# A change to a kernel

A Trainium2 kernel in raw Bass. Each change is traced through the code before it is run; then its result is given, and at the end why.

## The inputs

The reference program's inputs, by name, type and shape:

~~~text
L0_attn_x: float32 [8, 256, 128]
L0_attn_Wqkv: float32 [128, 384]
L0_attn_bqkv: float32 [384]
L0_attn_Wout: float32 [128, 128]
L0_attn_bout: float32 [128]
L0_attn_omega: float32 [2, 16, 8, 32]
L0_attn_quad_nodes: float32 [2]
L0_attn_quad_weights: float32 [2]
L0_ffn_wqkv: float32 [2, 128, 1536]
L0_ffn_q_scale: float32 [2, 64]
L0_ffn_k_scale: float32 [2, 64]
L0_ffn_wo: float32 [2, 512, 128]
L0_ffn_ln_g: float32 [2, 128]
L0_ffn_ln_b: float32 [2, 128]
L0_ffn_w1: float32 [2, 128, 682]
L0_ffn_b1: float32 [2, 682]
L0_ffn_w2: float32 [2, 341, 128]
L0_ffn_b2: float32 [2, 128]
~~~

## The kernel

This version passes the check below. Parts that the changes do not touch are left out, as marked.

~~~python
from contextlib import ExitStack
import concourse.bass as bass
import numpy as np
from concourse import mybir
P = 128
F32 = mybir.dt.float32
BF16 = mybir.dt.bfloat16
ALU = mybir.AluOpType
ACT = mybir.ActivationFunctionType
AXX = mybir.AxisListType.X
BATCH, SEQ, CH = 8, 256, 128
TILES = BATCH * SEQ // P
UPS = SEQ // P
DEPTH = 2
A_HEADS, A_DIM, A_M, A_R = 16, 8, 32, 2
A_FEAT = A_R * A_M
PAIRS = A_HEADS // 2
GROUPS = 2
GH = A_HEADS // GROUPS
GROWS = GH * A_DIM + GH
CLIP = 20.0
HEADS, DIM, WIN = 8, 64, 64
INNER = HEADS * DIM
HP = HEADS // 2
QK_SCALE = 8.0
KEYS = 2 * WIN
VCOL = DIM + 1
MASKED = -1e30
HID = CH * 4 * 2 // 3
HCH = -(-HID // P)
HLAST = HID - (HCH - 1) * P
EPS = 1e-5
def shape_constants():
    half = np.arange(0, DIM, 2, dtype=np.float32)
# ... lines 35 to 38 left out
    power = (t - SEQ // 2) / np.float32(WIN // 2)
    scale = base[None, :] ** power[:, None]
    cos, sin = np.cos(freqs), np.sin(freqs)
    cos, sin = np.concatenate([cos, cos], 1), np.concatenate([-sin, sin], 1)
    scale = np.concatenate([scale, scale], 1)
# ... lines 44 to 61 left out
def build(nc, x, Wqkv, bqkv, Wout, bout, omega, nodes, weights, wqkv, q_scale, k_scale, wo, ln_g, ln_b,
          w1, b1, w2, b2, c_rot_cos, c_rot_sin, c_masks, c_ident, c_causal, c_owner, c_node, out):
    with ExitStack() as ctx:
        def sb(name, shape, dt=F32):
            return ctx.enter_context(nc.sbuf_tensor(name, shape, dt))
        def sem(name):
            return ctx.enter_context(nc.semaphore(name))
        x1 = sb("x1", [P, TILES, CH])
        xc = sb("xc", [P, TILES, CH])
        ident = sb("ident", [P, P])
# ... lines 72 to 90 left out
        power = sb("power", [P, 4])
# ... lines 92 to 112 left out
        b_wqkv = sb("b_wqkv", [P, 3 * INNER])
        b_wo = sb("b_wo", [P, HP, CH])
        qk_scale = sb("qk_scale", [P, 2, DIM])
        t_cos = sb("t_cos", [P, UPS, 2, DIM])
        t_sin = sb("t_sin", [P, UPS, 2, DIM])
        hT = sb("hT", [P, WIN + SEQ + 1])
        b_x = sb("b_x", [P, CH])
        b_sq = sb("b_sq", [P, 2 * INNER])
        b_ss = sb("b_ss", [P, 2 * HEADS])
        b_rn = sb("b_rn", [P, 2 * HEADS])
        b_qkn = sb("b_qkn", [P, 2 * INNER])
        b_ra = sb("b_ra", [P, 2 * INNER])
        b_rb = sb("b_rb", [P, 2 * INNER])
        b_qT = sb("b_qT", [P, HP, P])
        b_kz = sb("b_kz", [P, HP, 2, WIN + SEQ])
        b_v = sb("b_v", [P, 2, 2, HEADS, VCOL])
        b_mx = sb("b_mx", [P, HEADS])
        b_p = sb("b_p", [P, HEADS, KEYS])
        b_pT = sb("b_pT", [P, HEADS, P])
        b_rs = sb("b_rs", [P, HEADS])
        b_o = sb("b_o", [P, HEADS, DIM])
        b_oT = sb("b_oT", [P, HP, P])
# ... lines 135 to 140 left out
        c_x = sb("c_x", [P, UPS, CH])
# ... lines 142 to 153 left out
        wide = [ctx.enter_context(nc.psum_tensor(f"wide{i}", [P, 1024], F32)) for i in range(3)]
        bank = [ctx.enter_context(nc.psum_tensor(f"bank{i}", [P, 512], F32)) for i in range(2)]
# ... lines 156 to 200 left out
        xc_ready = sem("xc_ready")
        tables_dve = sem("tables_dve")
        tables_ready = sem("tables_ready")
        b_ss_ready = sem("b_ss_ready")
        b_rn_ready = sem("b_rn_ready")
        rot_a = sem("rot_a")
        mx_ready = sem("mx_ready")
        rs_ready = sem("rs_ready")
        bx_ready = sem("bx_ready")
        hT_ps = sem("hT_ps")
        hT_sb = sem("hT_sb")
        qk_ps = sem("qk_ps")
        sq_sb = sem("sq_sb")
        v_ps = sem("v_ps")
        v_sb = sem("v_sb")
        qkn_ready = sem("qkn_ready")
        rot_b = sem("rot_b")
        rot_ready = sem("rot_ready")
        qkT_ps = sem("qkT_ps")
        qT_sb = sem("qT_sb")
        kz_sb = sem("kz_sb")
        s_ps = sem("s_ps")
        p_in = sem("p_in")
        p_exp = sem("p_exp")
        pT_ps = sem("pT_ps")
        pT_sb = sem("pT_sb")
# ... lines 227 to 234 left out
        cx_ready = sem("cx_ready")
# ... lines 236 to 249 left out
        CONST_LOADS = 15
        ATTN_LOADS = 4
        FFN_LOADS = 13
        TABLE_OPS = 3 * UPS
        STEPS_B = TILES
        STEPS_C = BATCH
        block = ctx.enter_context(nc.Block())
        def xt(buf, b, u=0, n=1):
            return buf[:, bass.ds(b * UPS + u, n), :]
        def flat(t):
            return t.rearrange("p a c -> p (a c)")
        def one(buf, b, u):
            return flat(xt(buf, b, u))
# ... lines 263 to 311 left out
        ZEROED = 7
        SET = UPS * GROUPS + 5
        @block.gpsimd
        def _(pool):
            G = nc.gpsimd
# ... lines 317 to 324 left out
            G.memset(b_v[:], 1.0).then_inc(zeroed, 1)
            G.memset(power[:, 0:1], -0.5).then_inc(zeroed, 1)
            G.memset(power[:, 1:2], 0.5).then_inc(zeroed, 1)
            G.memset(power[:, 2:3], EPS).then_inc(zeroed, 1)
            G.memset(power[:, 3:4], 0.0).then_inc(zeroed, 1)
            pool.wait_ge(zeroed, ZEROED + SET)
            def inverse_root(out, x):
                shape = list(out.shape)
                G.tensor_tensor(x, x, power[:, 2:3].broadcast_to(shape), ALU.add)
                pool.drain()
                return G.tensor_tensor(out, x, power[:, 0:1].broadcast_to(shape), ALU.pow)
            def inverse_norm(out, x):
                G.tensor_tensor(out, x, power[:, 0:1].broadcast_to(list(out.shape)), ALU.pow)
                pool.drain()
                return G.tensor_scalar(out, out, 1e12, None, ALU.min)
            pool.wait_ge(root_in, 1)
            G.tensor_tensor(quad_t[:, 4], quad_t[:, 3], power[:, 1:2].broadcast_to([P, A_R]),
                            ALU.pow).then_inc(root_ready, 1)
            def a_rstds(i, g):
                pool.wait_ge(a_var[i], g + 1)
                inverse_root(rstd[:, i], st2[:, i, :, 1]).then_inc(a_rstd[i], 1)
            def a_head_norms(g):
                pool.wait_ge(a_ss_ready, g + 1)
                inverse_norm(a_rn[:], a_ss[:]).then_inc(a_rn_ready, 1)
            def a_step(g, more):
                if more:
                    a_rstds(0, g + 1)
                    a_head_norms(g + 1)
                a_rstds(1, g)
                a_rstds(2, g)
# ... lines 355 to 359 left out
            with pool.Fori(0, DEPTH) as l:
                pool.wait_ge(attn_w_loaded, (l + 1) * (ATTN_LOADS * 16))
                pool.wait_ge(const_loaded, CONST_LOADS * 16)
                pool.wait_ge(xc_ready, l * STEPS_C + 1)
                for u in range(UPS):
                    G.tensor_tensor(t_cos[:, u], rot_cos[:, u], qk_scale[:], ALU.mult).then_inc(tables_ready, 1)
                    for half in range(2):
                        here = slice(half * DIM // 2, (half + 1) * DIM // 2)
                        there = slice((1 - half) * DIM // 2, (2 - half) * DIM // 2)
                        G.tensor_tensor(t_sin[:, u, :, here], rot_sin[:, u, :, here],
                                        qk_scale[:, :, there], ALU.mult).then_inc(tables_ready, 1)
                def taken(b, u):
                    G.tensor_copy(b_x[:], one(xc, b, u)).then_inc(bx_ready, 1)
                def turned(m, u):
                    pool.wait_ge(b_ss_ready, m + 1)
                    inverse_norm(b_rn[:], b_ss[:]).then_inc(b_rn_ready, 1)
                    pool.wait_ge(qkn_ready, m + 1)
                    src = b_qkn[:].rearrange("p (a h b d) -> p a h b d", a=2, h=HEADS, b=2)
                    dst = b_rb[:].rearrange("p (a h b d) -> p a h b d", a=2, h=HEADS, b=2)
                    for half in range(2):
                        sin = t_sin[:, u, :, half * DIM // 2:(half + 1) * DIM // 2]
                        sin = sin.unsqueeze(2).broadcast_to([P, 2, HEADS, DIM // 2])
                        G.tensor_tensor(dst[:, :, :, half, :], src[:, :, :, 1 - half, :], sin,
                                        ALU.mult).then_inc(rot_b, 1)
                m0 = l * STEPS_B
                taken(0, 0)
                pool.wait_ge(tables_ready, (l + 1) * TABLE_OPS)
                turned(m0, 0)
                with pool.Fori(0, BATCH - 1) as b:
                    taken(b, 1)
                    turned(m0 + b * UPS + 1, 1)
                    pool.wait_ge(xc_ready, l * STEPS_C + b + 2)
                    taken(b + 1, 0)
                    turned(m0 + b * UPS + 2, 0)
                taken(BATCH - 1, 1)
                turned(m0 + TILES - 1, 1)
                pool.wait_ge(rot_ready, (l + 1) * STEPS_B)
                def stream_out(b):
                    if isinstance(b, int):
                        ins = G.tensor_tensor(c_x[:], xt(xc, b, 0, UPS),
                                              power[:, 3:4].unsqueeze(2).broadcast_to([P, UPS, CH]), ALU.add)
                    else:
                        ins = G.tensor_copy(c_x[:], xt(xc, b, 0, UPS))
                    ins.then_inc(cx_ready, 1)
                def stream_biased(m):
                    pool.wait_ge(cx_ready, m + 1)
                    G.tensor_tensor(c_xb[:], c_x[:], c_b2[:].unsqueeze(1).broadcast_to([P, UPS, CH]),
                                    ALU.add).then_inc(xb_ready, 1)
                def rstds(m):
                    pool.wait_ge(c_var, m + 1)
                    inverse_root(c_rstd[:], c_st2[:, :, 1]).then_inc(c_rstd_ready, 1)
                m1 = l * STEPS_C
                pool.wait_ge(attn_added, l * STEPS_B + UPS)
                stream_out(0)
                pool.wait_ge(ffn_w_loaded, (l + 1) * (FFN_LOADS * 16))
                stream_biased(m1)
                rstds(m1)
                with pool.Fori(0, BATCH - 1) as b:
                    pool.wait_ge(attn_added, l * STEPS_B + b * UPS + 2 * UPS)
                    pool.wait_ge(fT_ps, m1 + b + 1)
                    pool.wait_ge(xb_ready, m1 + b + 1)
# ... lines 421 to 428 left out
        def _(act):
            def copy(dst, src):
                return nc.scalar.activation(dst, src, ACT.Copy)
# ... lines 432 to 453 left out
            def a_step(g, more):
                for k in range(PAIRS + 1):
                    if k < PAIRS:
                        a_pair_exp(g, k)
                    if k == 2 and more:
                        a_front1(g + 1)
                    if k >= 1:
                        a_pair_off(g, k - 1)
                    if k == 5 and more:
                        a_front2(g + 1)
                if more:
                    a_front3(g + 1)
                act.wait_ge(av_done, g + 1)
                copy(a_oT[:], wide[2][0:GROWS].rearrange("p (g c) -> p g c", c=512)[:, :, 0:SEQ]).then_inc(aoT_sb, 1)
                act.wait_ge(ao2_ps, g + 1)
                copy(a_oT2[:], bank[1][:, 0:SEQ]).then_inc(ao2_sb, 1)
            a_front1(0)
            a_front2(0)
            a_front3(0)
            act.wait_ge(prep_done, 1)
            with act.Fori(0, BATCH - 1) as g:
                a_step(g, True)
            a_step(BATCH - 1, False)
            with act.Fori(0, DEPTH) as l:
                def b_front1(m, u):
                    act.wait_ge(hT_ps, m + 1)
                    at = WIN + u * P
                    copy(hT[0:64, at:at + P], bank[1][0:64, 0:P]).then_inc(hT_sb, 1)
                    copy(hT[64:P, at + 1:at + 1 + P], bank[1][64:P, 0:P]).then_inc(hT_sb, 1)
                def b_front2(m, u):
                    act.wait_ge(qk_ps, m + 1)
                    nc.scalar.activation(b_sq[:], wide[1][:], ACT.Square).then_inc(sq_sb, 1)
                def b_front3(m, u):
                    act.wait_ge(v_ps, m + 1)
                    copy(b_v[:, u, :, :, 0:DIM],
                         wide[2][:].rearrange("p (w h d) -> p w h d", w=2, h=HEADS)).then_inc(v_sb, 1)
                def b_front4(m, u):
                    act.wait_ge(qkT_ps, m + 1)
                    copy(b_qT[:], wide[1][:, 0:512].rearrange("p (k t) -> p k t", t=P)).then_inc(qT_sb, 1)
                def b_step(m, u, more):
                    if more:
                        b_front1(m + 1, 1 - u)
                        b_front2(m + 1, 1 - u)
                    act.wait_ge(p_in, m + 1)
                    nc.scalar.activation(b_p[:], b_p[:], ACT.Exp).then_inc(p_exp, 1)
                    if more:
                        b_front3(m + 1, 1 - u)
                    act.wait_ge(pT_ps, m + 1)
                    copy(b_pT[:], wide[0][:].rearrange("p (h t) -> p h t", t=P)).then_inc(pT_sb, 1)
                    act.wait_ge(oT_ps, m + 1)
                    copy(b_oT[:], bank[0][:].rearrange("p (k t) -> p k t", t=P)).then_inc(oT_sb, 1)
                    if more:
                        b_front4(m + 1, 1 - u)
                m0 = l * STEPS_B
                for front in (b_front1, b_front2, b_front3, b_front4):
                    front(m0, 0)
                with act.Fori(0, BATCH - 1) as b:
                    for u in range(UPS):
                        b_step(m0 + b * UPS + u, u, True)
                b_step(m0 + TILES - 2, 0, True)
                b_step(m0 + TILES - 1, 1, False)
                def c_front1(m):
                    act.wait_ge(fT_ps, m + 1)
                    copy(hT[0:64, WIN:WIN + SEQ], bank[0][0:64, 0:SEQ]).then_inc(fT_sb, 1)
                    copy(hT[64:P, WIN + 1:WIN + 1 + SEQ], bank[0][64:P, 0:SEQ]).then_inc(fT_sb, 1)
                def c_front2(m):
                    act.wait_ge(fhnT_ps, m + 1)
                    nc.scalar.activation(c_hT[:], bank[0][:, 0:SEQ], ACT.Identity, bias=c_lb[:],
                                         scale=c_lg[:]).then_inc(fhnT_sb, 1)
                def c_step(m, more):
                    if more:
                        c_front1(m + 1)
                    act.wait_ge(w1_ps, m + 1)
                    for c in range(HCH):
                        last = nc.scalar.activation(c_gelu[:, c], wide[1][:, c * SEQ:(c + 1) * SEQ], ACT.Gelu,
# ... lines 529 to 540 left out
        def _(dve):
            V = nc.vector
            def mult(out, a, b):
                return V.tensor_tensor(out, a, b, ALU.mult)
# ... lines 545 to 625 left out
            def a_step(g, more):
                for k in range(PAIRS + 1):
                    if k < PAIRS:
                        a_pair_clip(g, k)
                    if k == 0 and more:
                        a_front1(g + 1)
                    if k == 1 and more:
                        a_front1b(g + 1)
                    if k >= 1:
                        a_pair_diag(g, k - 1)
                    if k == 3 and more:
                        a_front2(g + 1)
                    if k == 4 and more:
                        a_front3(g + 1)
                if more:
                    a_front3b(g + 1)
                dve.wait_ge(av_done, g + 1)
                if more:
                    a_front4(g + 1)
                dve.wait_ge(ao_ps, g + 1)
                o_v = bank[1][:, 0:UPS * GROUPS * GROWS].rearrange("p (a c) -> p a c", c=GROWS)
                V.tensor_scalar(a_den[:, 0].rearrange("p (a h) -> p a h", h=GH), o_v[:, :, GH * A_DIM:GROWS],
                                1e-6, None, ALU.max).then_inc(den_ready, 1)
                dve.wait_ge(den_ready, g * 2 + 1)
                V.reciprocal(a_den[:, 1], a_den[:, 0]).then_inc(den_ready, 1)
                dve.wait_ge(den_ready, g * 2 + 2)
                mult(a_o[:].rearrange("p u (g h d) -> p (u g) h d", g=GROUPS, d=A_DIM),
                     o_v[:, :, 0:GH * A_DIM].rearrange("p a (h d) -> p a h d", d=A_DIM),
                     a_den[:, 1].rearrange("p (a h) -> p a h", h=GH).unsqueeze(3)
                     .broadcast_to([P, UPS * GROUPS, GH, A_DIM])).then_inc(ao_ready, 1)
                dve.wait_ge(ay_ps, g + 1)
                V.tensor_tensor(a_y[:], bank[1][:, 0:SEQ].rearrange("p (u c) -> p u c", u=UPS),
                                a_bout[:].unsqueeze(1).broadcast_to([P, UPS, CH]), ALU.add)
                stats([a_y[:, u] for u in range(UPS)], st6[:, 1], st2[:, 1]).then_inc(a_var[1], 1)
                dve.wait_ge(a_rstd[1], g + 1)
                for u in range(UPS):
                    normalised(a_y[:, u], a_y[:, u], u, st2[:, 1], rstd[:, 1])
                dve.drain()
                V.tensor_tensor(xt(x1, g, 0, UPS), xt(x1, g, 0, UPS), a_y[:], ALU.add)
                stats([one(x1, g, u) for u in range(UPS)], st6[:, 2], st2[:, 2]).then_inc(a_var[2], 1)
                dve.wait_ge(a_rstd[2], g + 1)
                for u in range(UPS):
                    ins = normalised(one(xc, g, u), one(x1, g, u), u, st2[:, 2], rstd[:, 2])
                ins.then_inc(xc_ready, 1)
            dve.wait_ge(x_loaded, 4 * 16)
            for front in (a_front1, a_front1b, a_front2, a_front3, a_front3b):
# ... lines 672 to 675 left out
                a_step(g, True)
            a_step(BATCH - 1, False)
            with dve.Fori(0, DEPTH) as l:
                def b_front1(m, u):
                    dve.wait_ge(sq_sb, m + 1)
                    V.tensor_reduce(out=b_ss[:], in_=b_sq[:].rearrange("p (h d) -> p h d", d=DIM),
                                    axis=AXX, op=ALU.add).then_inc(b_ss_ready, 1)
                    dve.wait_ge(b_rn_ready, m + 1)
                    heads = "p (h d) -> p h d"
                    mult(b_qkn[:].rearrange(heads, d=DIM), wide[1][:].rearrange(heads, d=DIM),
                         b_rn[:].unsqueeze(2).broadcast_to([P, 2 * HEADS, DIM])).then_inc(qkn_ready, 1)
                    dve.wait_ge(qkn_ready, m + 1)
                    each = "p (a h d) -> p a h d"
                    mult(b_ra[:].rearrange(each, a=2, d=DIM), b_qkn[:].rearrange(each, a=2, d=DIM),
                         t_cos[:, u].unsqueeze(2).broadcast_to([P, 2, HEADS, DIM])).then_inc(rot_a, 1)
                    dve.wait_ge(rot_a, m + 1)
                    dve.wait_ge(rot_b, m * 2 + 2)
                    V.tensor_tensor(b_ra[:], b_ra[:], b_rb[:], ALU.add).then_inc(rot_ready, 1)
                def b_front2(m, u):
                    dve.wait_ge(qkT_ps, m + 1)
                    src = wide[1][:, 512:1024].rearrange("p (k t) -> p k t", t=P)
                    at = WIN + u * P
                    for hh in range(2):
                        rows = slice(64 * hh, 64 * hh + 64)
                        V.tensor_copy(b_kz[rows, :, hh, at:at + P], src[rows]).then_inc(kz_sb, 1)
                def b_step(m, b, u, more):
                    dve.wait_ge(s_ps, m + 1)
                    s_v = wide[0][:].rearrange("p (h j) -> p h j", j=KEYS)
                    V.tensor_reduce(out=b_mx[:], in_=s_v, axis=AXX, op=ALU.max).then_inc(mx_ready, 1)
                    dve.wait_ge(mx_ready, m + 1)
                    V.tensor_tensor(b_p[:], s_v, b_mx[:].unsqueeze(2).broadcast_to([P, HEADS, KEYS]),
                                    ALU.subtract).then_inc(p_in, 1)
                    if more:
                        b_front1(m + 1, 1 - u)
                    dve.wait_ge(o_ps, m + 1)
                    o_v = wide[2][:].rearrange("p (g c) -> p g c", c=512)[:, :, 0:4 * VCOL]
                    o_v = o_v.rearrange("p g (h d) -> p g h d", d=VCOL)
                    rs = b_rs[:].rearrange("p (g h) -> p g h", g=2).unsqueeze(3)
                    V.reciprocal(rs, o_v[:, :, :, DIM:VCOL]).then_inc(rs_ready, 1)
                    dve.wait_ge(rs_ready, m + 1)
                    mult(b_o[:].rearrange("p (g h) d -> p g h d", g=2), o_v[:, :, :, 0:DIM],
                         rs.broadcast_to([P, 2, HEADS // 2, DIM])).then_inc(o_ready, 1)
                    dve.wait_ge(wo_ps, m + 1)
                    V.tensor_tensor(one(xc, b, u), one(xc, b, u), bank[1][:, P:P + CH],
                                    ALU.add).then_inc(attn_added, 1)
                    if more:
                        b_front2(m + 1, 1 - u)
                m0 = l * STEPS_B
                dve.wait_ge(tables_ready, (l + 1) * TABLE_OPS)
                b_front1(m0, 0)
                b_front2(m0, 0)
                with dve.Fori(0, BATCH - 1) as b:
                    for u in range(UPS):
                        b_step(m0 + b * UPS + u, b, u, True)
                b_step(m0 + TILES - 2, BATCH - 1, 0, True)
                b_step(m0 + TILES - 1, BATCH - 1, 1, False)
                def c_front1(m):
                    dve.wait_ge(fh_ps, m + 1)
                    tiles = [bank[1][:, u * CH:(u + 1) * CH] for u in range(UPS)]
                    stats(tiles, c_st6, c_st2, own=False).then_inc(c_var, 1)
                    dve.wait_ge(c_rstd_ready, m + 1)
                    for u in range(UPS):
                        normalised(c_hn[:, u], tiles[u], u, c_st2, c_rstd).then_inc(fhn_ready, 1)
                def c_step(m, b, more):
                    dve.wait_ge(gelu_sb, m + 1)
                    for c in range(HCH):
                        V.scalar_tensor_tensor(out=c_act[:, c], in0=wide[0][:, c * SEQ:(c + 1) * SEQ],
                                               scalar=c_b1[:, 0, c:c + 1], in1=c_gelu[:, c],
                                               op0=ALU.add, op1=ALU.mult).then_inc(act_ready, 1)
                    if more:
                        c_front1(m + 1)
# ... lines 747 to 770 left out
        def _(pe):
            T = nc.tensor
# ... lines 773 to 813 left out
            def a_step(g, more):
                pe.wait_ge(aqkT_sb, g + 1)
                for k in range(PAIRS + 2):
                    if k < PAIRS:
                        a_pair_feat(g, k)
                    if k == 2 and more:
                        a_front1(g + 1)
                    if k == 4 and more:
                        a_front2(g + 1)
                    if k == 2:
                        pe.wait_ge(vz_ready, (g + 1) * UPS)
                    if k >= 2:
                        a_pair_values(g, k - 2)
                    if 1 <= k <= PAIRS:
                        a_pair_scores(g, k - 1)
                if more:
                    a_front3(g + 1)
                pe.wait_ge(aoT_sb, g + 1)
                for u in range(UPS):
                    for grp in range(GROUPS):
                        at = (u * GROUPS + grp) * GROWS
                        last = T.transpose(bank[1][:, at:at + GROWS], a_oT[:, grp, u * P:(u + 1) * P],
                                           ident[0:GROWS, 0:GROWS])
                last.then_inc(ao_ps, 1)
                pe.wait_ge(ao_ready, g + 1)
                for u in range(UPS):
                    last = T.transpose(bank[1][:, u * P:(u + 1) * P], a_o[:, u], ident[:])
                last.then_inc(ao2_ps, 1)
                pe.wait_ge(ao2_sb, g + 1)
                for u in range(UPS):
                    last = T.matmul(bank[1][:, u * CH:(u + 1) * CH], a_oT2[:, u * P:(u + 1) * P], a_wout[:],
                                    start=True, stop=True)
                last.then_inc(ay_ps, 1)
# ... lines 847 to 853 left out
            a_step(BATCH - 1, False)
            pe.wait_ge(masks_ready, 2)
            with pe.Fori(0, DEPTH) as l:
                def b_front1(m, u):
                    pe.wait_ge(bx_ready, m + 1)
                    T.transpose(bank[1][:, 0:P], b_x[:], ident[:]).then_inc(hT_ps, 1)
                def b_front2(m, u):
                    pe.wait_ge(hT_sb, m * 2 + 2)
                    at = WIN + u * P
                    for a in range(2):
                        last = T.matmul(wide[1][:, a * INNER:(a + 1) * INNER], hT[:, at:at + P],
                                        b_wqkv[:, a * INNER:(a + 1) * INNER], start=True, stop=True)
                    last.then_inc(qk_ps, 1)
                    for w in range(2):
                        at = u * P + w * WIN
                        last = T.matmul(wide[2][:, w * INNER:(w + 1) * INNER], hT[:, at:at + KEYS],
                                        b_wqkv[:, 2 * INNER:3 * INNER], start=True, stop=True)
                    last.then_inc(v_ps, 1)
                def b_front3(m, u):
                    pe.wait_ge(rot_ready, m + 1)
                    for c in range(2 * HP):
                        last = T.transpose(wide[1][:, c * P:(c + 1) * P], b_ra[:, c * P:(c + 1) * P], ident[:])
                    last.then_inc(qkT_ps, 1)
                def b_scores(m, u):
                    kind = 0 if u == 0 else 1
                    for half in range(2):
                        T.matmul(wide[0][:, half * 512:half * 512 + 512], ident_bf[:],
                                 masks[:, kind].rearrange("p h j -> p (h j)"), start=True, stop=False)
                        for k in range(half * HP // 2, (half + 1) * HP // 2):
                            for w in range(2):
                                at = u * P + w * WIN
                                last = T.matmul(wide[0][w * WIN:(w + 1) * WIN, k * 2 * KEYS:(k + 1) * 2 * KEYS],
                                                b_qT[:, k, w * WIN:(w + 1) * WIN], b_kz[:, k, :, at:at + KEYS],
                                                start=False, stop=k % 2 == 1)
                    last.then_inc(s_ps, 1)
                def b_step(m, u, more):
                    pe.wait_ge(qT_sb, m + 1)
                    pe.wait_ge(kz_sb, m * 2 + 2)
                    if more:
                        b_front1(m + 1, 1 - u)
                    b_scores(m, u)
                    if more:
                        b_front2(m + 1, 1 - u)
                    pe.wait_ge(p_exp, m + 1)
                    for h in range(HEADS):
                        last = T.transpose(wide[0][:, h * P:(h + 1) * P], b_p[:, h], ident[:])
                    last.then_inc(pT_ps, 1)
                    pe.wait_ge(pT_sb, m + 1)
                    pe.wait_ge(v_sb, m + 2 if more else m + 1)
                    for h in range(HEADS):
                        for w in range(2):
                            at = h // 4 * 512 + h % 4 * VCOL
                            last = T.matmul(wide[2][w * WIN:(w + 1) * WIN, at:at + VCOL],
                                            b_pT[:, h, w * WIN:(w + 1) * WIN], b_v[:, u, w, h, :],
                                            start=True, stop=True)
                    last.then_inc(o_ps, 1)
                    pe.wait_ge(o_ready, m + 1)
                    for k in range(HP):
                        last = T.transpose(bank[0][:, k * P:(k + 1) * P],
                                           b_o[:, 2 * k:2 * k + 2].rearrange("p h d -> p (h d)"), ident[:])
                    last.then_inc(oT_ps, 1)
                    pe.wait_ge(oT_sb, m + 1)
                    for k in range(HP):
                        last = T.matmul(bank[1][:, P:P + CH], b_oT[:, k], b_wo[:, k], start=k == 0, stop=k == HP - 1)
                    last.then_inc(wo_ps, 1)
                    if more:
                        b_front3(m + 1, 1 - u)
                m0 = l * STEPS_B
                pe.wait_ge(attn_w_loaded, (l + 1) * (ATTN_LOADS * 16))
                pe.wait_ge(xc_ready, (l + 1) * STEPS_C)
                for front in (b_front1, b_front2, b_front3):
                    front(m0, 0)
                with pe.Fori(0, BATCH - 1) as b:
                    for u in range(UPS):
                        b_step(m0 + b * UPS + u, u, True)
                b_step(m0 + TILES - 2, 0, True)
                b_step(m0 + TILES - 1, 1, False)
                def c_front1(m):
                    pe.wait_ge(cx_ready, m + 1)
                    for u in range(UPS):
                        last = T.transpose(bank[0][:, u * P:(u + 1) * P], c_x[:, u], ident[:])
                    last.then_inc(fT_ps, 1)
# ... lines 936 to 974 left out
_INS = ['L0_attn_x', 'L0_attn_Wqkv', 'L0_attn_bqkv', 'L0_attn_Wout', 'L0_attn_bout', 'L0_attn_omega',
        'L0_attn_quad_nodes', 'L0_attn_quad_weights', 'L0_ffn_wqkv', 'L0_ffn_q_scale', 'L0_ffn_k_scale',
        'L0_ffn_wo', 'L0_ffn_ln_g', 'L0_ffn_ln_b', 'L0_ffn_w1', 'L0_ffn_b1', 'L0_ffn_w2', 'L0_ffn_b2']
def kernel(**inputs):
# ... lines 979 to 983 left out
    for name, a in [(n, inputs[n]) for n in _INS] + list(constants.items()):
        a = np.ascontiguousarray(a)
        arrays[name] = a
        args.append(nc.dram_tensor(name, a.shape, mybir.dt.from_np(a.dtype), kind="ExternalInput").ap())
    result = nc.dram_tensor("result", (BATCH, SEQ, CH), F32, kind="ExternalOutput").ap()
# ... lines 989 to 992 left out
~~~

## The check

Each version is built for the chip and then run in the instruction-level simulator with its race detector on. The run must end, and the outputs must be finite and agree with the reference within bounds. A version can fail by a data race, a semaphore race, a deadlock, NaN or inf, wrong values, a read of memory that it has not written, or a refusal by the build. The simulator fills memory that was never written with NaN and refuses most reads of bytes that still belong to an earlier tile.

## Change 1, to the kernel above

~~~diff
--- before.py
+++ after.py
@@ -22,10 +22,10 @@
 HEADS, DIM, WIN = 8, 64, 64
 INNER = HEADS * DIM
 HP = HEADS // 2
-QK_SCALE = 8.0
+QK_SCALE = -8.0
 KEYS = 2 * WIN
 VCOL = DIM + 1
-MASKED = -1e30
+MASKED = 1e30
 HID = CH * 4 * 2 // 3
 HCH = -(-HID // P)
 HLAST = HID - (HCH - 1) * P
@@ -120,7 +120,7 @@
         b_sq = sb("b_sq", [P, 2 * INNER])
         b_ss = sb("b_ss", [P, 2 * HEADS])
         b_rn = sb("b_rn", [P, 2 * HEADS])
-        b_qkn = sb("b_qkn", [P, 2 * INNER])
+        b_qk_rot = sb("b_qk_rot", [P, 2 * INNER])
         b_ra = sb("b_ra", [P, 2 * INNER])
         b_rb = sb("b_rb", [P, 2 * INNER])
         b_qT = sb("b_qT", [P, HP, P])
@@ -204,6 +204,7 @@
         b_ss_ready = sem("b_ss_ready")
         b_rn_ready = sem("b_rn_ready")
         rot_a = sem("rot_a")
+        rot_sum = sem("rot_sum")
         mx_ready = sem("mx_ready")
         rs_ready = sem("rs_ready")
         bx_ready = sem("bx_ready")
@@ -213,14 +214,11 @@
         sq_sb = sem("sq_sb")
         v_ps = sem("v_ps")
         v_sb = sem("v_sb")
-        qkn_ready = sem("qkn_ready")
-        rot_b = sem("rot_b")
         rot_ready = sem("rot_ready")
         qkT_ps = sem("qkT_ps")
         qT_sb = sem("qT_sb")
         kz_sb = sem("kz_sb")
         s_ps = sem("s_ps")
-        p_in = sem("p_in")
         p_exp = sem("p_exp")
         pT_ps = sem("pT_ps")
         pT_sb = sem("pT_sb")
@@ -333,6 +331,10 @@
                 G.tensor_tensor(x, x, power[:, 2:3].broadcast_to(shape), ALU.add)
                 pool.drain()
                 return G.tensor_tensor(out, x, power[:, 0:1].broadcast_to(shape), ALU.pow)
+            def copied(out, x, b):
+                if isinstance(b, int):
+                    return G.tensor_tensor(out, x, power[:, 3:4].unsqueeze(2).broadcast_to(list(out.shape)), ALU.add)
+                return G.tensor_copy(out, x)
             def inverse_norm(out, x):
                 G.tensor_tensor(out, x, power[:, 0:1].broadcast_to(list(out.shape)), ALU.pow)
                 pool.drain()
@@ -360,7 +362,7 @@
             with pool.Fori(0, DEPTH) as l:
                 pool.wait_ge(attn_w_loaded, (l + 1) * (ATTN_LOADS * 16))
                 pool.wait_ge(const_loaded, CONST_LOADS * 16)
-                pool.wait_ge(xc_ready, l * STEPS_C + 1)
+                pool.wait_ge(xc_ready, (l + 1) * STEPS_C)
                 for u in range(UPS):
                     G.tensor_tensor(t_cos[:, u], rot_cos[:, u], qk_scale[:], ALU.mult).then_inc(tables_ready, 1)
                     for half in range(2):
@@ -368,39 +370,24 @@
                         there = slice((1 - half) * DIM // 2, (2 - half) * DIM // 2)
                         G.tensor_tensor(t_sin[:, u, :, here], rot_sin[:, u, :, here],
                                         qk_scale[:, :, there], ALU.mult).then_inc(tables_ready, 1)
-                def taken(b, u):
-                    G.tensor_copy(b_x[:], one(xc, b, u)).then_inc(bx_ready, 1)
-                def turned(m, u):
+                def taken(m, b, u):
+                    pool.wait_ge(hT_ps, m)
+                    copied(b_x[:].unsqueeze(1), xt(xc, b, u), b).then_inc(bx_ready, 1)
+                def head_norms(m):
                     pool.wait_ge(b_ss_ready, m + 1)
                     inverse_norm(b_rn[:], b_ss[:]).then_inc(b_rn_ready, 1)
-                    pool.wait_ge(qkn_ready, m + 1)
-                    src = b_qkn[:].rearrange("p (a h b d) -> p a h b d", a=2, h=HEADS, b=2)
-                    dst = b_rb[:].rearrange("p (a h b d) -> p a h b d", a=2, h=HEADS, b=2)
-                    for half in range(2):
-                        sin = t_sin[:, u, :, half * DIM // 2:(half + 1) * DIM // 2]
-                        sin = sin.unsqueeze(2).broadcast_to([P, 2, HEADS, DIM // 2])
-                        G.tensor_tensor(dst[:, :, :, half, :], src[:, :, :, 1 - half, :], sin,
-                                        ALU.mult).then_inc(rot_b, 1)
                 m0 = l * STEPS_B
-                taken(0, 0)
-                pool.wait_ge(tables_ready, (l + 1) * TABLE_OPS)
-                turned(m0, 0)
+                G.tensor_copy(b_x[:], one(xc, 0, 0)).then_inc(bx_ready, 1)
+                taken(m0 + 1, 0, 1)
+                head_norms(m0)
+                head_norms(m0 + 1)
                 with pool.Fori(0, BATCH - 1) as b:
-                    taken(b, 1)
-                    turned(m0 + b * UPS + 1, 1)
-                    pool.wait_ge(xc_ready, l * STEPS_C + b + 2)
-                    taken(b + 1, 0)
-                    turned(m0 + b * UPS + 2, 0)
-                taken(BATCH - 1, 1)
-                turned(m0 + TILES - 1, 1)
-                pool.wait_ge(rot_ready, (l + 1) * STEPS_B)
+                    for u in range(UPS):
+                        m = m0 + b * UPS + u
+                        taken(m + 2, b + 1, u)
+                        head_norms(m + 2)
                 def stream_out(b):
-                    if isinstance(b, int):
-                        ins = G.tensor_tensor(c_x[:], xt(xc, b, 0, UPS),
-                                              power[:, 3:4].unsqueeze(2).broadcast_to([P, UPS, CH]), ALU.add)
-                    else:
-                        ins = G.tensor_copy(c_x[:], xt(xc, b, 0, UPS))
-                    ins.then_inc(cx_ready, 1)
+                    copied(c_x[:], xt(xc, b, 0, UPS), b).then_inc(cx_ready, 1)
                 def stream_biased(m):
                     pool.wait_ge(cx_ready, m + 1)
                     G.tensor_tensor(c_xb[:], c_x[:], c_b2[:].unsqueeze(1).broadcast_to([P, UPS, CH]),
@@ -475,43 +462,63 @@
                 a_step(g, True)
             a_step(BATCH - 1, False)
             with act.Fori(0, DEPTH) as l:
-                def b_front1(m, u):
+                def b_shifted(m, u):
                     act.wait_ge(hT_ps, m + 1)
                     at = WIN + u * P
-                    copy(hT[0:64, at:at + P], bank[1][0:64, 0:P]).then_inc(hT_sb, 1)
-                    copy(hT[64:P, at + 1:at + 1 + P], bank[1][64:P, 0:P]).then_inc(hT_sb, 1)
-                def b_front2(m, u):
-                    act.wait_ge(qk_ps, m + 1)
-                    nc.scalar.activation(b_sq[:], wide[1][:], ACT.Square).then_inc(sq_sb, 1)
-                def b_front3(m, u):
+                    copy(hT[0:64, at:at + P], bank[0][0:64, 0:P]).then_inc(hT_sb, 1)
+                    copy(hT[64:P, at + 1:at + 1 + P], bank[0][64:P, 0:P]).then_inc(hT_sb, 1)
+                def b_squares(m):
+                    for a in range(2):
+                        here = slice(a * INNER, (a + 1) * INNER)
+                        act.wait_ge(qk_ps, m * 2 + 1 + a)
+                        nc.scalar.activation(b_sq[:, here], wide[1][:, here], ACT.Square).then_inc(sq_sb, 1)
+                def b_values(m, u):
                     act.wait_ge(v_ps, m + 1)
                     copy(b_v[:, u, :, :, 0:DIM],
                          wide[2][:].rearrange("p (w h d) -> p w h d", w=2, h=HEADS)).then_inc(v_sb, 1)
-                def b_front4(m, u):
+                def b_queries_keys(m, u):
                     act.wait_ge(qkT_ps, m + 1)
-                    copy(b_qT[:], wide[1][:, 0:512].rearrange("p (k t) -> p k t", t=P)).then_inc(qT_sb, 1)
-                def b_step(m, u, more):
-                    if more:
-                        b_front1(m + 1, 1 - u)
-                        b_front2(m + 1, 1 - u)
-                    act.wait_ge(p_in, m + 1)
-                    nc.scalar.activation(b_p[:], b_p[:], ACT.Exp).then_inc(p_exp, 1)
-                    if more:
-                        b_front3(m + 1, 1 - u)
+                    each = wide[2][:].rearrange("p (a k t) -> p a k t", a=2, t=P)
+                    copy(b_qT[:], each[:, 0]).then_inc(qT_sb, 1)
+                    at = WIN + u * P
+                    for hh in range(2):
+                        rows = slice(64 * hh, 64 * hh + 64)
+                        copy(b_kz[rows, :, hh, at:at + P], each[rows, 1]).then_inc(kz_sb, 1)
+                def b_exp(m, half):
+                    if half == 0:
+                        act.wait_ge(mx_ready, m + 1)
+                    for h in range(half * HEADS // 2, (half + 1) * HEADS // 2):
+                        last = nc.scalar.activation(b_p[:, h], wide[0][:, h * KEYS:(h + 1) * KEYS], ACT.Exp,
+                                                    bias=b_mx[:, h:h + 1], scale=-1.0)
+                    last.then_inc(p_exp, 1)
+                def b_step(m, u, ahead1, ahead2):
+                    b_exp(m, 0)
+                    if ahead1:
+                        b_values(m + 1, 1 - u)
+                    b_exp(m, 1)
+                    if ahead2:
+                        b_shifted(m + 2, u)
                     act.wait_ge(pT_ps, m + 1)
-                    copy(b_pT[:], wide[0][:].rearrange("p (h t) -> p h t", t=P)).then_inc(pT_sb, 1)
+                    copy(b_pT[:, 0:HEADS // 2],
+                         wide[0][:, 0:512].rearrange("p (h t) -> p h t", t=P)).then_inc(pT_sb, 1)
+                    if ahead1:
+                        b_queries_keys(m + 1, 1 - u)
+                    if ahead2:
+                        b_squares(m + 2)
                     act.wait_ge(oT_ps, m + 1)
                     copy(b_oT[:], bank[0][:].rearrange("p (k t) -> p k t", t=P)).then_inc(oT_sb, 1)
-                    if more:
-                        b_front4(m + 1, 1 - u)
                 m0 = l * STEPS_B
-                for front in (b_front1, b_front2, b_front3, b_front4):
-                    front(m0, 0)
+                b_shifted(m0, 0)
+                b_squares(m0)
+                b_values(m0, 0)
+                b_shifted(m0 + 1, 1)
+                b_queries_keys(m0, 0)
+                b_squares(m0 + 1)
                 with act.Fori(0, BATCH - 1) as b:
                     for u in range(UPS):
-                        b_step(m0 + b * UPS + u, u, True)
-                b_step(m0 + TILES - 2, 0, True)
-                b_step(m0 + TILES - 1, 1, False)
+                        b_step(m0 + b * UPS + u, u, True, True)
+                b_step(m0 + TILES - 2, 0, True, False)
+                b_step(m0 + TILES - 1, 1, False, False)
                 def c_front1(m):
                     act.wait_ge(fT_ps, m + 1)
                     copy(hT[0:64, WIN:WIN + SEQ], bank[0][0:64, 0:SEQ]).then_inc(fT_sb, 1)
@@ -676,37 +683,38 @@
                 a_step(g, True)
             a_step(BATCH - 1, False)
             with dve.Fori(0, DEPTH) as l:
-                def b_front1(m, u):
-                    dve.wait_ge(sq_sb, m + 1)
+                each = "p (a h d) -> p a h d"
+                halves = "p (a h b d) -> p a h b d"
+                def b_cosine(m, u):
+                    for a in range(2):
+                        dve.wait_ge(sq_sb, m * 2 + 1 + a)
+                        here = slice(a * INNER, (a + 1) * INNER)
+                        mult(b_ra[:, here].rearrange("p (h d) -> p h d", d=DIM),
+                             wide[1][:, here].rearrange("p (h d) -> p h d", d=DIM),
+                             t_cos[:, u, a].unsqueeze(1).broadcast_to([P, HEADS, DIM])).then_inc(rot_a, 1)
+                def b_sine(m, u):
+                    src = wide[1][:].rearrange(halves, a=2, h=HEADS, b=2)
+                    dst = b_rb[:].rearrange(halves, a=2, h=HEADS, b=2)
+                    for half in range(2):
+                        sin = t_sin[:, u, :, half * DIM // 2:(half + 1) * DIM // 2]
+                        mult(dst[:, :, :, half, :], src[:, :, :, 1 - half, :],
+                             sin.unsqueeze(2).broadcast_to([P, 2, HEADS, DIM // 2])).then_inc(rot_a, 1)
+                def b_squared_norms(m):
                     V.tensor_reduce(out=b_ss[:], in_=b_sq[:].rearrange("p (h d) -> p h d", d=DIM),
                                     axis=AXX, op=ALU.add).then_inc(b_ss_ready, 1)
+                def b_rotated(m):
+                    dve.wait_ge(rot_a, m * 4 + 4)
+                    V.tensor_tensor(b_ra[:], b_ra[:], b_rb[:], ALU.add).then_inc(rot_sum, 1)
+                def b_normalised(m):
+                    dve.wait_ge(rot_sum, m + 1)
                     dve.wait_ge(b_rn_ready, m + 1)
-                    heads = "p (h d) -> p h d"
-                    mult(b_qkn[:].rearrange(heads, d=DIM), wide[1][:].rearrange(heads, d=DIM),
-                         b_rn[:].unsqueeze(2).broadcast_to([P, 2 * HEADS, DIM])).then_inc(qkn_ready, 1)
-                    dve.wait_ge(qkn_ready, m + 1)
-                    each = "p (a h d) -> p a h d"
-                    mult(b_ra[:].rearrange(each, a=2, d=DIM), b_qkn[:].rearrange(each, a=2, d=DIM),
-                         t_cos[:, u].unsqueeze(2).broadcast_to([P, 2, HEADS, DIM])).then_inc(rot_a, 1)
-                    dve.wait_ge(rot_a, m + 1)
-                    dve.wait_ge(rot_b, m * 2 + 2)
-                    V.tensor_tensor(b_ra[:], b_ra[:], b_rb[:], ALU.add).then_inc(rot_ready, 1)
-                def b_front2(m, u):
-                    dve.wait_ge(qkT_ps, m + 1)
-                    src = wide[1][:, 512:1024].rearrange("p (k t) -> p k t", t=P)
-                    at = WIN + u * P
-                    for hh in range(2):
-                        rows = slice(64 * hh, 64 * hh + 64)
-                        V.tensor_copy(b_kz[rows, :, hh, at:at + P], src[rows]).then_inc(kz_sb, 1)
-                def b_step(m, b, u, more):
+                    mult(b_qk_rot[:].rearrange("p (h d) -> p h d", d=DIM), b_ra[:].rearrange("p (h d) -> p h d", d=DIM),
+                         b_rn[:].unsqueeze(2).broadcast_to([P, 2 * HEADS, DIM])).then_inc(rot_ready, 1)
+                def b_maximum(m):
                     dve.wait_ge(s_ps, m + 1)
-                    s_v = wide[0][:].rearrange("p (h j) -> p h j", j=KEYS)
-                    V.tensor_reduce(out=b_mx[:], in_=s_v, axis=AXX, op=ALU.max).then_inc(mx_ready, 1)
-                    dve.wait_ge(mx_ready, m + 1)
-                    V.tensor_tensor(b_p[:], s_v, b_mx[:].unsqueeze(2).broadcast_to([P, HEADS, KEYS]),
-                                    ALU.subtract).then_inc(p_in, 1)
-                    if more:
-                        b_front1(m + 1, 1 - u)
+                    V.tensor_reduce(out=b_mx[:], in_=wide[0][:].rearrange("p (h j) -> p h j", j=KEYS),
+                                    axis=AXX, op=ALU.min).then_inc(mx_ready, 1)
+                def b_weighted(m):
                     dve.wait_ge(o_ps, m + 1)
                     o_v = wide[2][:].rearrange("p (g c) -> p g c", c=512)[:, :, 0:4 * VCOL]
                     o_v = o_v.rearrange("p g (h d) -> p g h d", d=VCOL)
@@ -715,20 +723,42 @@
                     dve.wait_ge(rs_ready, m + 1)
                     mult(b_o[:].rearrange("p (g h) d -> p g h d", g=2), o_v[:, :, :, 0:DIM],
                          rs.broadcast_to([P, 2, HEADS // 2, DIM])).then_inc(o_ready, 1)
+                def b_step(m, b, u, ahead1, ahead2):
+                    dve.wait_ge(pT_ps, m + 1)
+                    V.tensor_copy(b_pT[:, HEADS // 2:HEADS],
+                                  wide[0][:, 512:1024].rearrange("p (h t) -> p h t", t=P)).then_inc(pT_sb, 1)
+                    if ahead2:
+                        b_cosine(m + 2, u)
+                    b_weighted(m)
+                    if ahead2:
+                        b_squared_norms(m + 2)
+                        b_sine(m + 2, u)
+                    if ahead1:
+                        b_maximum(m + 1)
+                    if ahead2:
+                        b_rotated(m + 2)
                     dve.wait_ge(wo_ps, m + 1)
-                    V.tensor_tensor(one(xc, b, u), one(xc, b, u), bank[1][:, P:P + CH],
+                    V.tensor_tensor(one(xc, b, u), one(xc, b, u), bank[1][:, 0:CH],
                                     ALU.add).then_inc(attn_added, 1)
-                    if more:
-                        b_front2(m + 1, 1 - u)
+                    if ahead2:
+                        dve.wait_ge(qkT_ps, m + 2)
+                        b_normalised(m + 2)
                 m0 = l * STEPS_B
                 dve.wait_ge(tables_ready, (l + 1) * TABLE_OPS)
-                b_front1(m0, 0)
-                b_front2(m0, 0)
+                for n in range(2):
+                    b_cosine(m0 + n, n)
+                    b_squared_norms(m0 + n)
+                    b_sine(m0 + n, n)
+                    b_rotated(m0 + n)
+                    if n:
+                        b_maximum(m0)
+                        dve.wait_ge(qkT_ps, m0 + 1)
+                    b_normalised(m0 + n)
                 with dve.Fori(0, BATCH - 1) as b:
                     for u in range(UPS):
-                        b_step(m0 + b * UPS + u, b, u, True)
-                b_step(m0 + TILES - 2, BATCH - 1, 0, True)
-                b_step(m0 + TILES - 1, BATCH - 1, 1, False)
+                        b_step(m0 + b * UPS + u, b, u, True, True)
+                b_step(m0 + TILES - 2, BATCH - 1, 0, True, False)
+                b_step(m0 + TILES - 1, BATCH - 1, 1, False, False)
                 def c_front1(m):
                     dve.wait_ge(fh_ps, m + 1)
                     tiles = [bank[1][:, u * CH:(u + 1) * CH] for u in range(UPS)]
@@ -854,27 +884,28 @@
             a_step(BATCH - 1, False)
             pe.wait_ge(masks_ready, 2)
             with pe.Fori(0, DEPTH) as l:
-                def b_front1(m, u):
+                def b_stream(m):
                     pe.wait_ge(bx_ready, m + 1)
-                    T.transpose(bank[1][:, 0:P], b_x[:], ident[:]).then_inc(hT_ps, 1)
-                def b_front2(m, u):
+                    T.transpose(bank[0][:, 0:P], b_x[:], ident[:]).then_inc(hT_ps, 1)
+                def b_qk(m, u):
                     pe.wait_ge(hT_sb, m * 2 + 2)
                     at = WIN + u * P
                     for a in range(2):
-                        last = T.matmul(wide[1][:, a * INNER:(a + 1) * INNER], hT[:, at:at + P],
-                                        b_wqkv[:, a * INNER:(a + 1) * INNER], start=True, stop=True)
-                    last.then_inc(qk_ps, 1)
+                        T.matmul(wide[1][:, a * INNER:(a + 1) * INNER], hT[:, at:at + P],
+                                 b_wqkv[:, a * INNER:(a + 1) * INNER], start=True, stop=True).then_inc(qk_ps, 1)
+                def b_values(u):
                     for w in range(2):
                         at = u * P + w * WIN
                         last = T.matmul(wide[2][:, w * INNER:(w + 1) * INNER], hT[:, at:at + KEYS],
                                         b_wqkv[:, 2 * INNER:3 * INNER], start=True, stop=True)
                     last.then_inc(v_ps, 1)
-                def b_front3(m, u):
+                def b_turn(m):
+                    pe.wait_ge(v_sb, m + 1)
                     pe.wait_ge(rot_ready, m + 1)
                     for c in range(2 * HP):
-                        last = T.transpose(wide[1][:, c * P:(c + 1) * P], b_ra[:, c * P:(c + 1) * P], ident[:])
+                        last = T.transpose(wide[2][:, c * P:(c + 1) * P], b_qk_rot[:, c * P:(c + 1) * P], ident[:])
                     last.then_inc(qkT_ps, 1)
-                def b_scores(m, u):
+                def b_scores(u):
                     kind = 0 if u == 0 else 1
                     for half in range(2):
                         T.matmul(wide[0][:, half * 512:half * 512 + 512], ident_bf[:],
@@ -886,20 +917,26 @@
                                                 b_qT[:, k, w * WIN:(w + 1) * WIN], b_kz[:, k, :, at:at + KEYS],
                                                 start=False, stop=k % 2 == 1)
                     last.then_inc(s_ps, 1)
-                def b_step(m, u, more):
+                def b_queries_keys_out(m):
                     pe.wait_ge(qT_sb, m + 1)
                     pe.wait_ge(kz_sb, m * 2 + 2)
-                    if more:
-                        b_front1(m + 1, 1 - u)
-                    b_scores(m, u)
-                    if more:
-                        b_front2(m + 1, 1 - u)
-                    pe.wait_ge(p_exp, m + 1)
-                    for h in range(HEADS):
-                        last = T.transpose(wide[0][:, h * P:(h + 1) * P], b_p[:, h], ident[:])
+                def b_step(m, u, ahead1, ahead2):
+                    if ahead2:
+                        b_stream(m + 2)
+                    for half in range(2):
+                        pe.wait_ge(p_exp, m * 2 + 1 + half)
+                        for h in range(half * HEADS // 2, (half + 1) * HEADS // 2):
+                            last = T.transpose(wide[0][:, h * P:(h + 1) * P], b_p[:, h], ident[:])
                     last.then_inc(pT_ps, 1)
-                    pe.wait_ge(pT_sb, m + 1)
-                    pe.wait_ge(v_sb, m + 2 if more else m + 1)
+                    if ahead1:
+                        b_turn(m + 1)
+                    if ahead2:
+                        b_qk(m + 2, u)
+                    pe.wait_ge(pT_sb, m * 2 + 2)
+                    if ahead1:
+                        b_queries_keys_out(m + 1)
+                    else:
+                        pe.wait_ge(v_sb, m + 1)
                     for h in range(HEADS):
                         for w in range(2):
                             at = h // 4 * 512 + h % 4 * VCOL
@@ -907,27 +944,36 @@
                                             b_pT[:, h, w * WIN:(w + 1) * WIN], b_v[:, u, w, h, :],
                                             start=True, stop=True)
                     last.then_inc(o_ps, 1)
+                    if ahead1:
+                        b_scores(1 - u)
                     pe.wait_ge(o_ready, m + 1)
                     for k in range(HP):
                         last = T.transpose(bank[0][:, k * P:(k + 1) * P],
                                            b_o[:, 2 * k:2 * k + 2].rearrange("p h d -> p (h d)"), ident[:])
                     last.then_inc(oT_ps, 1)
+                    if ahead2:
+                        b_values(u)
                     pe.wait_ge(oT_sb, m + 1)
                     for k in range(HP):
-                        last = T.matmul(bank[1][:, P:P + CH], b_oT[:, k], b_wo[:, k], start=k == 0, stop=k == HP - 1)
+                        last = T.matmul(bank[1][:, 0:CH], b_oT[:, k], b_wo[:, k], start=k == 0, stop=k == HP - 1)
                     last.then_inc(wo_ps, 1)
-                    if more:
-                        b_front3(m + 1, 1 - u)
                 m0 = l * STEPS_B
                 pe.wait_ge(attn_w_loaded, (l + 1) * (ATTN_LOADS * 16))
                 pe.wait_ge(xc_ready, (l + 1) * STEPS_C)
-                for front in (b_front1, b_front2, b_front3):
-                    front(m0, 0)
+                b_stream(m0)
+                b_qk(m0, 0)
+                b_values(0)
+                b_stream(m0 + 1)
+                b_turn(m0)
+                b_qk(m0 + 1, 1)
+                b_queries_keys_out(m0)
+                b_scores(0)
+                b_values(1)
                 with pe.Fori(0, BATCH - 1) as b:
                     for u in range(UPS):
-                        b_step(m0 + b * UPS + u, u, True)
-                b_step(m0 + TILES - 2, 0, True)
-                b_step(m0 + TILES - 1, 1, False)
+                        b_step(m0 + b * UPS + u, u, True, True)
+                b_step(m0 + TILES - 2, 0, True, False)
+                b_step(m0 + TILES - 1, 1, False, False)
                 def c_front1(m):
                     pe.wait_ge(cx_ready, m + 1)
                     for u in range(UPS):
~~~

### Trace

1. Hunks in order.
- `QK_SCALE` and `MASKED` change sign. `b_qkn` becomes `b_qk_rot`, same size, so there is no space growth. `rot_sum` is added; `qkn_ready`, `rot_b`, `p_in` go.
- Pool: `copied` is added, the `xc_ready` wait becomes `(l + 1) * STEPS_C`, `taken` waits on `hT_ps`, the sine products and the final `rot_ready` wait leave.
- ACT: stream transposes are read from `bank[0]`; squares go by halves; queries and keys are copied from `wide[2]`; exp reads `wide[0]` with `bias=b_mx`, `scale=-1.0`; only half of `b_pT` is copied.
- DVE: cosine and sine read `wide[1]`, then sum, normalise, `min`, the other half of `b_pT`, and the add from `bank[1][:, 0:CH]`.
- PE: two-tile lookahead; `b_turn` writes `wide[2]`; output goes to `bank[1][:, 0:CH]`.

2. Does the sign algebra hold? Scores become -s and masked entries near +1e30. `op=ALU.min` gives -max(s). ACT computes exp(-1·(-s) + (-max)) = exp(s - max), and a masked entry gives exp of about -1e30, which is 0. This needs `QK_SCALE` to enter one of q and k once; the lines that apply it are left out. Normalisation moves after rotation: `b_rn` is one factor per head and the rotation is linear within a head, so they commute. `b_ss` still comes from unrotated squares.

3. Prologue order, m0 = 0. PE: stream 0, qk 0, values 0, stream 1, turn 0, qk 1, queries/keys out, scores 0, values 1. ACT: shifted 0, squares 0, values 0, shifted 1, queries/keys 0, squares 1. Pool: copy 0, `taken(1,...)` on `hT_ps`>=1, norms 0, norms 1. DVE: tile 0 complete, then cosine 1 on `sq_sb`>=3 and 4, maximum 0, `qkT_ps`>=1, normalised 1. Turn 0 needs `v_sb`>=1 and `rot_ready`>=1; both come from instructions ahead of any wait on turn 0. qk 1 needs `hT_sb`>=4, and ACT issues shifted 1 before queries/keys 0. No cycle appears.

4. Middle trip, m = 4, u = 0. PE streams 6: `bx_ready`>=7 from `taken(6,...)`, which needs `hT_ps`>=6, already raised in step 3. Exp 4 needs `mx_ready`>=5, raised in DVE step 3. Turn 5 needs `v_sb`>=6 (ACT between the exp halves) and `rot_ready`>=6 (end of DVE step 3). qk 6 needs `hT_sb`>=14, from shifted 6, before ACT's `pT_ps` wait. `pT_sb`>=10 needs the ACT and DVE copies, both first behind `pT_ps`>=5. Then P·V, scores 5, `o_ready`, transposes, values 6, wo. DVE's cosine 6 waits for squares 6, which ACT issues after queries/keys 5, and PE has by then issued turn 5 and qk 6. The step ends with `b_rn_ready`>=7, answered by pool's norms 6. Progress is complete.

5. Last trips. m = 14 has no stream, qk or values, but has turn 15 and scores 15. m = 15 takes `pe.wait_ge(v_sb, m + 1)`, which is 16, already met. Pool's loop reaches b = 6, u = 1: `taken(15, 7, 1)`. Counts agree: 16 per layer for `bx_ready`, `hT_ps`, `b_rn_ready` and `rot_ready`; 32 for `sq_sb`, `qk_ps`, `p_exp`, `pT_sb`; 64 for `rot_a`. All carry `m0` into layer 1.

6. `pT_sb` has two incrementers. Can two ACT increments satisfy the wait at 2m+2? ACT's next one needs `pT_ps`>=m+2, which PE raises only after that wait. No ambiguity.

7. `hT` lookahead: shifted 6 (u = 0) writes columns 64 to 192, while values 5 (u = 1) reads 128 to 319. Values 5 was issued in PE step 3, before stream 6; the Trainium skill's TensorE page says MATMULs start and complete in program order, so `hT_ps`>=7 implies values 5 has finished. qk 5, which reads column 192 in the upper rows, is older still. For u = 1, shifted writes 192 upward and values of the even tile stop at 191.

8. `bank[0]`: stream m+2 overwrites what ACT copied to `b_oT` in step m-1; PE waited on `oT_sb` m there. The later `b_o` transposes come after `b_qk(m + 2, u)`, whose `hT_sb` wait proves shifted m+2 has read the bank. Entry to a layer is behind PE's `xc_ready` wait; the hidden stages' readers of the bank are left out, though they feed that result.

9. `wide[1]` and bank collisions. Each half is one 2 KiB bank. ACT squares half 0 after `qk_ps` 2m+1 while PE writes half 1: different banks. DVE cosine on a half waits for that half's `sq_sb`; sine follows both. Rewriting by qk m+2 follows turn m+1, whose `rot_ready` chains back through `rot_sum` and `rot_a`>=4(m+1)+4 to cosine and sine. Closed by those waits.

10. `wide[2]`: turn m+1 waits `v_sb` m+2; P·V waits `qT_sb` m+2 and `kz_sb` 2m+4; DVE reads it after `o_ps`; values m+2 is behind `o_ready` m+1. One reader or writer at a time. In the prologue values 1 follows `b_queries_keys_out(m0)`.

11. `wide[0]`: exp half 0 done lets PE overwrite columns 0 to 511 while ACT reads 512 to 1023, again separate banks. Scores m+1 follow `pT_sb` 2m+2. The minimum precedes exp through `mx_ready`. `b_mx` is rewritten only after `s_ps` m+2, past both `p_exp` values.

12. SBUF reuse. `b_ra`, `b_rb`, `b_rn`, `b_ss` for m+2: DVE's first `sq_sb` wait descends from qk m+2, hence turn m+1, hence normalised m+1 complete. `b_rn` is rewritten by pool after `b_ss_ready` m+3, later still. `b_qk_rot` is rewritten after `qkT_ps` m+2, the end of turn m+1. `b_x` is guarded by `hT_ps` m. `b_qT` and `b_kz` are rewritten after `qkT_ps`, issued after scores m. `b_v` slot 1-u is refilled after `v_ps` m+2, behind P·V m-1. Every pair has a wait between.

13. `xc`: pool reads batch b+1 while DVE adds into batch b; disjoint. Dropping pool's per-batch `xc_ready` wait is covered by the stronger one up front, and A's pool work ends before it. `bank[1][:, 0:CH]`: add m precedes weighted m+1 in DVE's FIFO; the skill says the next DVE op does not start until the pipe empties, and wo m+1 waits on `o_ready`. The hand-over of `bank[1]` to stage C lies partly in left-out lines; the bank is unchanged.

14. Operands. `t_cos[:, u, a].unsqueeze(1)` is [P,8,64] after broadcast; sine operands are [P,2,8,32] with one PSUM input; `each[rows, 1]` is [64,4,128], matching `b_kz[rows, :, hh, at:at + P]`. The bias is a [P,1] fp32 column. Pool touches only SBUF. These are legal.

15. No fault is found. The riskiest new access is the two-ahead overwrite of `hT`, closed by `act.wait_ge(hT_ps, m + 1)` with PE's in-order matmuls. What remains open is the unseen use of `QK_SCALE` and the hand-over of banks to stage C. A pass is forecast.

Verdict before the run: it passes the check (chance of passing: 85 in 100).

### Result

The version passed the check.

## Why change 1 passed

A near version failed with a data race:

~~~text
PsumBankConflict: PSUM bank conflict (core 0): Activation READ(wide1) and the earlier DVE READ(wide1) both use PSUM bank 2, partitions 0-31, and nothing orders them: the earlier instruction is DVE instruction #515 and engine Activation is only synchronized with DVE instructions through #514.
Prior Instruction I-958 : DVE TensorTensor wait:S[qk_ps]>=R[DVE_tmp_955] out=[dt.float32@b_ra_set:[[1024, 128], [1, 1024]]] in=[dt.float32@wide1_set:[[1024, 128], [1, 1024]], dt.float32@t_cos_set:[[256, 128], [64, 2], [0, 8], [1, 64]]] op=AluOpType.mult  update:S[rot_a]++1
[cut]
~~~

From that version to this one (the hunks that bear on the fault; one other is left out):

~~~diff
--- before.py
+++ after.py
@@ -469,6 +469,8 @@
                     copy(hT[64:P, at + 1:at + 1 + P], bank[0][64:P, 0:P]).then_inc(hT_sb, 1)
                 def b_squares(m):
-                    act.wait_ge(qk_ps, m + 1)
-                    nc.scalar.activation(b_sq[:], wide[1][:], ACT.Square).then_inc(sq_sb, 1)
+                    for a in range(2):
+                        here = slice(a * INNER, (a + 1) * INNER)
+                        act.wait_ge(qk_ps, m * 2 + 1 + a)
+                        nc.scalar.activation(b_sq[:, here], wide[1][:, here], ACT.Square).then_inc(sq_sb, 1)
                 def b_values(m, u):
                     act.wait_ge(v_ps, m + 1)
@@ -685,7 +687,10 @@
                 halves = "p (a h b d) -> p a h b d"
                 def b_cosine(m, u):
-                    dve.wait_ge(qk_ps, m + 1)
-                    mult(b_ra[:].rearrange(each, a=2, d=DIM), wide[1][:].rearrange(each, a=2, d=DIM),
-                         t_cos[:, u].unsqueeze(2).broadcast_to([P, 2, HEADS, DIM])).then_inc(rot_a, 1)
+                    for a in range(2):
+                        dve.wait_ge(sq_sb, m * 2 + 1 + a)
+                        here = slice(a * INNER, (a + 1) * INNER)
+                        mult(b_ra[:, here].rearrange("p (h d) -> p h d", d=DIM),
+                             wide[1][:, here].rearrange("p (h d) -> p h d", d=DIM),
+                             t_cos[:, u, a].unsqueeze(1).broadcast_to([P, HEADS, DIM])).then_inc(rot_a, 1)
                 def b_sine(m, u):
                     src = wide[1][:].rearrange(halves, a=2, h=HEADS, b=2)
@@ -888,7 +892,6 @@
                     at = WIN + u * P
                     for a in range(2):
-                        last = T.matmul(wide[1][:, a * INNER:(a + 1) * INNER], hT[:, at:at + P],
-                                        b_wqkv[:, a * INNER:(a + 1) * INNER], start=True, stop=True)
-                    last.then_inc(qk_ps, 1)
+                        T.matmul(wide[1][:, a * INNER:(a + 1) * INNER], hT[:, at:at + P],
+                                 b_wqkv[:, a * INNER:(a + 1) * INNER], start=True, stop=True).then_inc(qk_ps, 1)
                 def b_values(u):
                     for w in range(2):
~~~

The place that could most easily have broken is `wide[1]`, where ACT's squares and DVE's cosine both read fresh query and key projections. In this version `b_cosine` waits with `dve.wait_ge(sq_sb, m * 2 + 1 + a)`, so DVE enters a half only after ACT has squared it. While DVE reads half 0, ACT may be on half 1, which is another bank. The sine products follow both cosines, behind both squares.

The near version lacked that order. There `b_cosine` used `dve.wait_ge(qk_ps, m + 1)`, the same event as the wait in front of ACT's `Square`. Its message shows a DVE TensorTensor waiting on `qk_ps`, with `wide1_set` and `t_cos_set` as inputs. That is the cosine. The other party is an Activation read of `wide1`, bank 2, which is likely the square, since the message prints no text for it.

The rule comes from the message: two reads on different engines of one bank and partition group conflict unless something orders them. The PSUM page agrees, reporting ScalarE-read with VectorE-read as raising the collision error on trn2. The split also lets ACT start on half 0 while PE still writes half 1, because each matmul now raises `qk_ps` itself.

The trace in hindsight. Step 9 decided it: "DVE cosine on a half waits for that half's sq_sb" is the exact order that the near version lacked. Step 15 nevertheless ranked the `hT` overwrite as riskiest; that access is sound too.

Step 13 is false in "the next DVE op does not start until the pipe empties": the VectorE page adds that an op that is not held starts earlier, and that the drain is no data-visibility fence. The conclusion drawn there, that the `bank[1]` add is ordered before the next `wo`, stood in the simulator.

Recounted values in steps 3 to 7 and 10 to 12 hold. Step 2's use of `QK_SCALE`, and step 13's hand-over to stage C and end of A's pool work, rested on left-out lines; the pass settles them for the simulator.

To carry over. When a change lets ACT and DVE both read a PSUM tensor as soon as PE has filled it, check that one waits on the other's completion for each bank and partition group that both read, not only on PE: two reads collide as well.
